# A change to a kernel

A Trainium2 kernel in raw Bass. Each change is traced through the code before it is run; then its result is given, and at the end why.

## The inputs

From the reference program:

~~~python
kernel_name = 'mk_hybrid_d1_jaxref_r8_6d8276'
~~~

The reference program's inputs, by name, type and shape:

~~~text
L0_attn_a_x: float32 [4, 1024, 256]
L0_attn_a_W_rvk: float32 [768, 256]
L0_attn_a_W_out: float32 [256, 256]
L0_attn_a_time_decay: float32 [256]
L0_attn_a_time_first: float32 [256]
L0_attn_b_wq: float32 [256, 256]
L0_attn_b_bq: float32 [256]
L0_attn_b_wk: float32 [256, 256]
L0_attn_b_bk: float32 [256]
L0_attn_b_wv: float32 [256, 256]
L0_attn_b_bv: float32 [256]
L0_attn_b_wg: float32 [256, 256]
L0_attn_b_bg: float32 [256]
L0_attn_b_wo: float32 [256, 256]
L0_attn_b_bo: float32 [256]
L0_attn_b_gn_w: float32 [256]
L0_attn_b_gn_b: float32 [256]
L0_attn_b_gamma: float32 [16]
L0_ffn_router_w: float32 [256, 64]
L0_ffn_router_bias: float32 [64]
L0_ffn_wg: float32 [64, 256, 64]
L0_ffn_wu: float32 [64, 256, 64]
L0_ffn_wd: float32 [64, 64, 256]
L0_ffn_swg: float32 [2, 256, 256]
L0_ffn_swu: float32 [2, 256, 256]
L0_ffn_swd: float32 [2, 256, 256]
~~~

## The kernel

This version passes the check below. Parts that the changes do not touch are left out, as marked.

~~~python
from contextlib import ExitStack
import concourse.bass as bass
from concourse import mybir
P = 128
F32 = mybir.dt.float32
BF16 = mybir.dt.bfloat16
I32 = mybir.dt.int32
U32 = mybir.dt.uint32
ALU = mybir.AluOpType
ACT = mybir.ActivationFunctionType
AX_X = mybir.AxisListType.X
EPS = 1e-5
# ... lines 13 to 42 left out
class Chain:
    def __init__(self, engine, sem, per_turn=0, turn=0, before=0):
        self.engine, self.sem, self.n = engine, sem, 0
        self.base = per_turn * turn + before
# ... lines 47 to 58 left out
def time_mix(nc, k, x, w_rvk, w_out, time_decay, time_first):
    B, T, C = x.shape
    TB = T // P
    CH = C // P
    N = 512
    BLK = N // P
    HALVES = B * T // N
    UNITS = HALVES * CH
    RING = 4
# ... lines 68 to 75 left out
    first = arena.take(CH)
# ... lines 77 to 102 left out
    with ExitStack() as ctx:
        sem = Sems(nc, ctx, "mix")
# ... lines 105 to 107 left out
        def sums(engine, steps, n):
            b, h, c = place(n)
            i, before = n % RING, slice(h * N, (h + 1) * N)
            engine.wait_ge(sem("pq_ready"), n + 1)
            engine.wait_ge(sem("exp1"), n + 1)
            engine.tensor_tensor(num[:, i, :], wa[:, i, :], p[:, b % 2, c, before], ALU.mult)
            steps.step(engine.tensor_tensor(wa[:, i, :], wa[:, i, :], q[:, b % 2, c, before], ALU.mult))
# ... lines 115 to 129 left out
        def _(act):
            act.dma_start(decay, time_decay.rearrange("(h p) -> p h", p=P), allow_slow_non_contiguous=True)\
                .then_inc(sem("tm"), 16)
            act.dma_start(first, time_first.rearrange("(h p) -> p h", p=P), allow_slow_non_contiguous=True)\
# ... lines 134 to 261 left out
        def _(dve):
# ... lines 263 to 270 left out
            def leads():
# ... lines 272 to 275 left out
                steps.link(dve.tensor_tensor(lead, first, decay, ALU.subtract))
# ... lines 277 to 289 left out
            def differences(n):
                _, h, c = place(n)
                before, after = slice(h * N, (h + 1) * N), slice(h * N + 1, (h + 1) * N + 1)
# ... lines 293 to 296 left out
                dve.scalar_tensor_tensor(delta[:, n % RING, :], pk[:, :], decay[:, c:c + 1], o[:, c, before],
# ... lines 298 to 316 left out
                for j in range(2):
                    dve.wait_ge(sem("op_full"), 2 * g + j + 1)
                    tiles = k.res[:, BLK * g + 2 * j:BLK * g + 2 * j + 2, :]
                    dve.tensor_tensor(tiles, tiles, banks[j][:, :].rearrange("p (j c) -> p j c", c=C), ALU.add)\
                        .then_inc(sem("op_read"), 1)
            statistics(0)
            leads()
            statistics(1)
            statistics(2)
            differences(0)
            for n in range(UNITS + 4):
                if n + 1 < UNITS:
                    differences(n + 1)
                if n % 2 == 1 and (n + 5) // 2 < HALVES:
                    statistics((n + 5) // 2)
                if n < UNITS:
                    states(n)
                if n % 2 == 1 and n >= 5:
                    add_output((n - 5) // 2)
                if 2 <= n < UNITS + 2:
                    outputs(n - 2)
                if n == UNITS - 1:
                    sums(dve, steps, n).then_inc(sem("last_sums"), 1)
            dve.wait_ge(sem("op_read"), 2 * HALVES)
class Slots:
    TAIL = 8
    NOWHERE = 32768
    def __init__(self, nc, tokens, width, experts, choices):
        self.tiles = tokens * choices // P + experts
        self.pairs = tokens * choices
        assert self.pairs <= self.NOWHERE
        self.x = [nc.dram_tensor(f"slots_x{turn}", (self.tiles * P, width + tail), F32, kind="Internal").ap()
                  for turn, tail in ((1, 0), (2, self.TAIL))]
        self.y = nc.dram_tensor("slots_y", (self.tiles * P, width), F32, kind="Internal").ap()
        self.y_of = nc.dram_tensor("pairs_y", (self.pairs, width), F32, kind="Internal").ap()
        self.expert = nc.dram_tensor("slots_expert", (self.tiles,), I32, kind="Internal").ap()
class Choices:
    def __init__(self, k, sem, ring, transfers, first=0):
        self.k, self.sem, self.ring, self.transfers, self.first = k, sem, ring, transfers, first
        self.G, self.K = ring.shape[1], ring.shape[2]
# ... lines 357 to 367 stand in the diff
            pool.indirect_dma_start(out=self.ring[:, t % self.G, i, :], in_=self.k.slots.y, out_offset=None,
                                    in_offset=bass.IndirectOffsetOnAxis(ap=self.k.slot[:, t, i:i + 1], axis=0))\
                .then_inc(self.sem(f"in{t % self.G}_{i % 2}"), 16)
    def load(self, sp, t):
        self.free(sp, t)
        rows = self.k.slots.y_of.rearrange("(t p i) d -> t p i d", p=P, i=self.K)
        sp.dma_start(self.ring[:, t % self.G], rows[t]).then_inc(self.sem(f"in{t % self.G}_0"), 16)
    def add_pair(self, dve, pair, turn, place):
        for i in range(self.K):
            self.add_part(dve, pair, turn, place, i)
    def add_part(self, dve, pair, turn, place, i):
        k = self.k
        for j in range(2):
            if i == 0:
                for parity in range(min(self.transfers, 2)):
                    transfers = self.transfers // 2 if self.transfers > 1 else 1
                    dve.wait_ge(self.sem(f"in{place + j}_{parity}"), 16 * transfers * turn + 16 * transfers)
            else:
                dve.wait_ge(self.sem("added"), 2 * self.K * (pair - self.first // 2) + 2 * i + j - 1)
            tile = one_tile(k.res, 2 * pair + j)
            weight = k.gate[:, bass.ds(2 * pair + j, 1), i:i + 1].rearrange("p o i -> p (o i)")
            dve.scalar_tensor_tensor(tile, self.ring[:, place + j, i, :], weight, tile, ALU.mult, ALU.add)\
                .then_inc(self.sem("added"), 1)
    def settled(self, dve, pairs):
        dve.wait_ge(self.sem("added"), 2 * self.K * (pairs - self.first // 2))
def experts(nc, k, phase, turn, scatters, early, sum_tiles, router_w, router_bias, w_gu, w_d, sw_gu, sw_d, out=None):
    NT, D = k.res.shape[1], k.res.shape[2]
    E = router_w.shape[1]
    F = w_d.shape[1]
    K = 4
    KH = D // P
    BLK = 4
    N = BLK * P
    NB = NT // BLK
    SH = sw_d.shape[0] // P
    NX = k.slots.tiles
    slots = k.slots
    x_slots = slots.x[scatters]
    FB = early
    FFN_LATER = range(FB, NB)
    W = x_slots.shape[1]
# ... lines 409 to 420 left out
    ends = arena.take(NB, E)
# ... lines 422 to 431 left out
    rstd = arena.take(NB, BLK)
    offset = arena.take(NB, BLK)
# ... lines 434 to 452 left out
    tile_expert_i = arena.take(2).bitcast(I32)
    sd = arena.take(SH, D)
    rw = arena.take(KH, E)
    bias = arena.take(BLK, E)
    stats = arena.take(BLK, 6)
    moments = arena.take(NB, BLK, 2)
    best = arena.take(BLK, 8)
    which = arena.take(BLK, 8).bitcast(U32)
    choices_of = arena.take(BLK, K)
    xnt += [arena.take(KH, N) for _ in range(TRING - 1)]
    sg = arena.take(2, N)
    sht = arena.take(HRING, N)
    assert arena.at <= k.ZERO_AT
    arena.at = at_experts
    XRING, XTRING, YRING, RING = (8, 2, 4, 8) if scatters else (5, 3, 4, 8)
    HTRING = 3 if scatters else 4
    xin = arena.take(XRING, 2, W)
    xt = arena.take(XTRING, 2 * KH * P)
    weights = arena.take(3, 2, KH, 2 * F)
    sig = arena.take(2, 2 * P)
    ht = arena.take(HTRING, 2 * P)
    wd_pair = arena.take(HTRING, D)
    ytile = arena.take(YRING, 2, D)
    if scatters:
        every_expert = arena.take(NX).bitcast(I32)
        hits = arena.take(4, K)
        target = arena.take(4)
        goes_to = every_expert
    elif out is None:
        assert arena.at <= k.ZERO_AT + 64
    G = 8
    if sum_tiles:
        arena.at = 0
        chosen_y = arena.take(G, K, D)
        late_sgu = arena.take(KH, 2 * SH * P)
        late_sd = arena.take(SH, D)
        late_xn = arena.take(max(len(FFN_LATER), 1), BLK, D)
        late_xnt = arena.take(2, KH * N).rearrange("p r (h n) -> p r h n", n=N)
        GRING, LATE_HRING = 3, 2 * SH
        late_sg = arena.take(GRING, N)
        late_sht = arena.take(LATE_HRING, N)
# ... lines 494 to 499 stand in the diff
        sem = Sems(nc, ctx, phase)
        wide = [ctx.enter_context(nc.psum_tensor(f"{phase}_wide{i}", [P, 2, N], F32)) for i in range(2)]
        narrow = [ctx.enter_context(nc.psum_tensor(f"{phase}_narrow{i}", [P, N], F32)) for i in range(4)]
        tp = narrow[0][:, :]
        down_ps = narrow[1][:, :].rearrange("p (j d) -> p j d", d=D)
        lg = narrow[2][:, 0:BLK * E].rearrange("p (j e) -> p j e", e=E)
        ranks = narrow[3][:, :].rearrange("p (j e) -> p j e", e=E)
        gate_ps = [wide[i][:, 0, :] for i in range(2)]
        up_ps = [wide[i][:, 1, :] for i in range(2)]
        def tp_of(n, h):
            return narrow[1][:, :] if n == 0 and h else tp
        handed = {"slots": sem("slots_handed"), "y": sem("y_handed")}
        def hand_over(engine, what):
            engine.sem_inc(handed[what], 1)
            engine.wait_ge(handed[what], 5)
        def route_sync(sp):
            sp.dma_start(rw, router_w.rearrange("(h p) n -> p h n", p=P)).then_inc(sem("rw"), 16)
            for j in range(BLK):
                sp.dma_start(bias[:, j, :], router_bias.rearrange("(o e) -> o e", o=1).to_broadcast([P, E]))\
                    .then_inc(sem("rw"), 16)
            sp.dma_start(sgu, sw_gu.rearrange("(h p) n -> p h n", p=P)).then_inc(sem("shared_w"), 16)
            sp.dma_start(sd, sw_d.rearrange("(j p) n -> p j n", p=P)).then_inc(sem("shared_w"), 16)
            sp.dma_start(wgu, w_gu.rearrange("(h p) e n -> p h e n", p=P)).then_inc(sem("wgu"), 16)
            def load_down(first, end):
                sp.dma_start(wd[0:F, first:end], w_d[first:end].rearrange("e f d -> f e d")).then_inc(k.wd_in, 16)
            assert XN_END % D == 0 and SGU_END % D == 0
            for n in range(NB):
                if n == NB - 2:
                    sp.wait_ge(sem("tile_expert"), 1)
                    sp.dma_start(slots.expert.rearrange("(p j) -> p j", j=2), tile_expert_i[0:NX // 2])\
                        .then_inc(sem("expert_out"), 16)
                    sp.wait_ge(sem("expert_out"), 16)
                    sp.dma_start(expert_row[0:1], slots.expert.rearrange("(o n) -> o n", o=1)).then_inc(sem("expert_in"), 16)
                if n == NB - 1:
                    sp.wait_ge(sem("gu_full"), SH * FB)
                    load_down(XN_END // D, SGU_END // D)
                    sp.wait_ge(sem("picks_done"), NB)
                    load_down(SGU_END // D, E)
                if n < NB - 1:
                    sp.wait_ge(sem(f"landed{n}"), LANDED)
                    load_down(BLK * n * W // D, BLK * (n + 1) * W // D)
            sp.wait_ge(sem("expert_in"), 16)
            sp.wait_ge(sem("wgu"), 16)
            hand_over(sp, "slots")
        def route_tensor(pe):
            def transposes(n, h):
                pe.wait_ge(sem("xn_done"), BLK * (n + 1))
                if n:
                    pe.wait_ge(sem("tp_read"), KH * n + h)
                for j in range(BLK):
                    last = pe.transpose(tp_of(n, h)[:, j * P:(j + 1) * P], xn[:, BLK * n + j, h * P:(h + 1) * P],
                                        k.ident[:, :])
                last.then_inc(sem("tp_full"), 1)
            def logits(n):
                pe.wait_ge(sem("tp_read"), KH * (n + 1))
                if n:
                    pe.wait_ge(sem("lg_copied"), n)
                for j in range(BLK):
                    for h in range(KH):
                        last = pe.matmul(lg[:, j, :], xnt[n % TRING][:, h, j * P:(j + 1) * P], rw[:, h, :],
                                         start=h == 0, stop=h == KH - 1)
                last.then_inc(sem("lg_full"), 1)
            def rank(n):
                pe.wait_ge(sem("chosen_ready"), n + 1)
                if n:
                    pe.wait_ge(sem("ranks_read"), n)
                pe.matmul(ranks[:, 0:BLK, :], k.tri_bf[:, :], chosen[:, :], start=True, stop=False, skip_group_check=True)
                for back in range(1, BLK):
                    pe.matmul(ranks[:, back:BLK, :], k.ones_bf[:, :], chosen[:, 0:(BLK - back) * E],
                              start=False, stop=back == BLK - 1, skip_group_check=True)
                for j in range(BLK):
                    last = pe.matmul(ranks[:, BLK, :], k.ones_bf[:, :], chosen[:, j * E:(j + 1) * E],
                                     start=j == 0, stop=j == BLK - 1, skip_group_check=True)
                last.then_inc(sem("ranked"), 1)
            def gate_up(n, j):
                q = SH * n + j
                pe.wait_ge(sem("tp_read"), KH * (n + 1))
                if q >= 2:
                    pe.wait_ge(sem("sht_ready"), q - 1)
                for bank, at in ((gate_ps[q % 2], j * P), (up_ps[q % 2], (SH + j) * P)):
                    for h in range(KH):
                        last = pe.matmul(bank[:, :], sgu[:, h, at:at + P], xnt[n % TRING][:, h, :],
                                         start=h == 0, stop=h == KH - 1)
# ... lines 583 to 610 left out
            for n in range(FB):
                a = n + AHEAD
                gate_up(n, 2)
                if a < NB:
                    transposes(a, 0)
                gate_up(n, 3)
                if a < NB:
# ... lines 618 to 620 left out
                if a < NB:
# ... lines 622 to 625 left out
                if a < NB:
                    rank(a)
                down(n, 1)
            pe.wait_ge(sem("tp_full"), KH * NB)
            pe.wait_ge(sem("lg_full"), NB)
            pe.wait_ge(sem("ranked"), NB)
# ... lines 632 to 634 left out
        def route_scalar(act):
# ... lines 636 to 674 left out
            for n in range(FB):
                a = n + AHEAD
                silu(n, 2)
                if a < NB:
                    keep_transposes(a, 0)
                silu(n, 3)
                if a < NB:
                    keep_transposes(a, 1)
                if n + 1 < FB:
                    silu(n + 1, 0)
                if a < NB:
                    keep_logits(a)
                if n + 1 < FB:
                    silu(n + 1, 1)
                if a + 1 < NB:
                    normalise(a + 1)
            act.preload_act_table(ACT.Exp)
            act.wait_ge(sem("gates_shifted"), 1)
            act.activation(gate, gate, ACT.Exp).then_inc(sem("gate_exps"), 1)
            act.wait_ge(sem("xn_done"), BLK * NB)
            act.wait_ge(sem("tp_read"), KH * NB)
            act.wait_ge(sem("lg_copied"), NB)
            act.wait_ge(sem("sg_ready"), SH * FB)
            act.wait_ge(sem("gate_exps"), 1)
            hand_over(act, "slots")
        def route_gpsimd(pool):
            pool.iota(tile_no[0:NX // 2], [[P, 2]], base=0, channel_multiplier=2 * P,
                      allow_small_or_imprecise_dtypes=True).then_inc(sem("tables"), 1)
            powers = Chain(pool, sem("power_steps"))
            def power(first, end):
                pool.wait_ge(sem("var_ready"), end)
                powers.link(pool.tensor_tensor(rstd[:, first:end], rstd[:, first:end],
                                               k.minus_half[:, 0:BLK * (end - first)].rearrange("p (n j) -> p n j", j=BLK),
                                               ALU.pow))
                pool.tensor_tensor(offset[:, first:end], offset[:, first:end], rstd[:, first:end], ALU.mult)\
                    .then_inc(sem("moments_ready"), end - first)
            if scatters:
                pool.iota(xn[:, :, D + K:D + 2 * K], [[K * P, NT], [1, K]], base=-slots.NOWHERE, channel_multiplier=K,
                          allow_small_or_imprecise_dtypes=True).then_inc(sem("tables"), 1)
            power(0, 1)
            power(1, 2)
            power(2, 5)
            pool.wait_ge(k.slots_zeroed, 16 * k.ZEROINGS * (1 + scatters))
            pool.wait_ge(sem("tables"), 2 if scatters else 1)
            for n in range(NB):
                pool.wait_ge(sem("xn_done"), BLK * (n + 1))
                pool.wait_ge(sem("slots_ready"), n + 1)
# ... lines 722 to 727 stand in the diff
                if n == 1:
                    power(5, 8)
            pool.wait_ge(sem("moments_ready"), NB)
            hand_over(pool, "slots")
        def route_vector(dve):
            steps = Chain(dve, sem("steps"))
            def statistics(n):
                for j in range(BLK):
                    steps.step(dve.bn_stats(stats[:, j, :], k.res[:, BLK * n + j, :]))
                steps.settled()
                for j in range(BLK):
                    steps.step(dve.bn_aggr(moments[:, n, j], stats[:, j, :]))
                steps.settled()
                steps.step(dve.tensor_scalar(rstd[:, n], moments[:, n, :, 1], EPS, None, ALU.add))
                steps.link(dve.tensor_scalar(offset[:, n], moments[:, n, :, 0], -1.0, None, ALU.mult))
                dve.sem_inc(sem("var_ready"), 1)
            def normalise_first(first):
                dve.wait_ge(sem("moments_ready"), 1)
                for j in range(first, BLK):
                    dve.tensor_scalar(xn[:, j, 0:D], k.res[:, j, :], rstd[:, 0, j:j + 1], offset[:, 0, j:j + 1],
                                      ALU.mult, ALU.add).then_inc(sem("xn_done"), 1)
            def choose(n):
                hots = hot[n % LRING]
                by_choice = hots.rearrange("p (t i) e -> p t i e", i=K)
                sums = chosen.rearrange("p (t e) -> p t e", e=E)
                dve.wait_ge(sem("lg_full"), n + 1)
                steps.link(dve.tensor_tensor(biased, lg[:, :, :], bias, ALU.add))
                dve.sem_inc(sem("lg_biased"), 1)
                for j in range(BLK):
                    steps.step(dve.max(best[:, j, :], biased[:, j, :]))
                steps.settled()
                for j in range(BLK):
                    steps.step(dve.max_index(which[:, j, :], best[:, j, :], biased[:, j, :]))
                steps.settled()
                choice = xn[:, BLK * n:BLK * (n + 1), D:D + K] if scatters else choices_of
                steps.link(dve.tensor_copy(choice, which[:, :, 0:K]))
                steps.link(dve.tensor_tensor(by_choice,
                                             k.iota64[:, 0:E].unsqueeze(1).unsqueeze(1).to_broadcast([P, BLK, K, E]),
                                             choice.unsqueeze(3).to_broadcast([P, BLK, K, E]), ALU.is_equal))
                steps.link(dve.tensor_tensor(sums, by_choice[:, :, 0, :], by_choice[:, :, 1, :], ALU.add))
                for i in range(2, K):
                    steps.link(dve.tensor_tensor(sums, sums, by_choice[:, :, i, :], ALU.add))
                dve.sem_inc(sem("chosen_ready"), 1)
# ... lines 771 to 832 left out
            def name_pages():
                HALF = NX // 2
                passed = picked.rearrange("p t e -> p (t e)")[0:HALF, 0:NB * E]
# ... lines 836 to 861 left out
            for n in range(FB):
# ... lines 863 to 866 left out
                if a <= NB:
# ... lines 868 to 871 left out
                if a < NB:
# ... lines 873 to 876 left out
                if a < NB:
                    slots_of(a)
                if a == NB - 1:
                    name_pages()
            add_down(FB - 1, 1)
            steps.link(dve.tensor_reduce(gate_max, gate, AX_X, ALU.max))
            steps.link(dve.tensor_tensor(gate, gate, gate_max.unsqueeze(2).to_broadcast([P, NT, K]), ALU.subtract))
            dve.sem_inc(sem("gates_shifted"), 1)
            dve.wait_ge(sem("gate_exps"), 1)
            steps.link(dve.tensor_reduce(gate_sum, gate, AX_X, ALU.add))
            steps.link(dve.reciprocal(gate_sum, gate_sum))
            steps.link(dve.tensor_tensor(gate, gate, gate_sum.unsqueeze(2).to_broadcast([P, NT, K]), ALU.mult))
            dve.wait_ge(sem("sht_ready"), SH * FB)
            dve.wait_ge(sem("down_read"), 2 * FB)
            hand_over(dve, "slots")
        def exp_sem(name):
            return sem("exp_" + name)
        xt_ps, h_ps, y_ps = narrow[0:2], narrow[2:4], wide
        x_v = x_slots.rearrange("(s p t) d -> s p t d", p=P, t=2)
        y_v = slots.y.rearrange("(s p t) d -> s p t d", p=P, t=2)
        NP = NX // 2
        HIDDEN, DOWN = 2, 4
        Y_LANDED = 32 if scatters else 16
        assert NP % RING == 0
        def load_experts(engine, held, first):
            row = expert_row[0:1, 2 * first:2 * (first + RING)]
            _, values = nc.values_load_multi_w_load_instructions(
                row, engines=[engine], min_val=0, max_val=E - 1,
                skip_runtime_bounds_check_because="tile_expert is an index below 64 by its mask")
            for at in range(RING):
                held[first + at] = values[2 * at:2 * at + 2]
        def copy_weights(engine, expert, n, j):
            return engine.tensor_copy(weights[:, n % 3, j], wgu[:, :, bass.ds(expert, 1), :].rearrange("p h o n -> p h (o n)"))
        def down_of(expert):
            return wd[0:F, bass.ds(expert, 1), :].rearrange("p o n -> p (o n)")
        def experts_sync(sp):
            def load(n):
                if n >= XRING:
                    sp.wait_ge(exp_sem("xt_full"), n - XRING + 1)
                    if scatters:
                        sp.wait_ge(exp_sem("targets"), (n - XRING) // 2 + 1)
                sp.dma_start(xin[:, n % XRING], x_v[n]).then_inc(exp_sem(f"x_in{n % XRING}"), 16)
            def store(n):
                sp.wait_ge(exp_sem("y_kept"), n + 1)
                sp.dma_start(y_v[n], ytile[:, n % YRING]).then_inc(exp_sem(f"y_out{n % YRING}"), 16)
            sp.wait_ge(sem(f"landed{NB - 1}"), LANDED)
            load(0)
            load(1)
            if scatters:
                sp.dma_start(every_expert, slots.expert.rearrange("(o n) -> o n", o=1).to_broadcast([P, NX]))\
                    .then_inc(exp_sem("every_expert"), 16)
            for n in range(2, XRING):
                load(n)
            first, end = BLK * (NB - 1) * W // D, BLK * NB * W // D
            sp.dma_start(wd[0:F, first:end], w_d[first:end].rearrange("e f d -> f e d")).then_inc(k.wd_in, 16)
            if scatters:
                for n in range(XRING, NP):
                    load(n)
            else:
                for s in range(NP + DOWN):
                    if s + XRING < NP:
                        load(s + XRING)
                    if s >= DOWN:
                        store(s - DOWN)
            hand_over(sp, "y")
        def experts_tensor(pe):
            def transposes(n):
                pe.wait_ge(exp_sem(f"x_in{n % XRING}"), 16 * (n // XRING + 1))
                if n >= 2:
                    pe.wait_ge(exp_sem("xt_read"), n - 1)
                for j in range(2):
                    for h in range(KH):
                        last = pe.transpose(xt_ps[n % 2][:, (j * KH + h) * P:(j * KH + h + 1) * P],
                                            xin[:, n % XRING, j, h * P:(h + 1) * P], k.ident[:, :])
                last.then_inc(exp_sem("xt_full"), 1)
            def hidden(n):
                pe.wait_ge(exp_sem("weights_ready"), 2 * (n + 1))
                pe.wait_ge(exp_sem("xt_read"), n + 1)
                if n >= 2:
                    pe.wait_ge(exp_sem("ht_ready"), n - 1)
                for j in range(2):
                    for h in range(KH):
                        last = pe.matmul(h_ps[n % 2][:, j * P:(j + 1) * P], weights[:, n % 3, j, h, :],
                                         xt[:, n % XTRING, (j * KH + h) * P:(j * KH + h + 1) * P],
                                         start=h == 0, stop=h == KH - 1)
                last.then_inc(exp_sem("h_full"), 1)
            def down(n):
                pe.wait_ge(exp_sem("ht_ready"), n + 1)
                for j in range(2):
# ... lines 966 to 986 left out
            pe.wait_ge(exp_sem("y_full"), NP)
            hand_over(pe, "y")
        def experts_scalar(act):
            act.preload_act_table(ACT.Silu)
            held = {}
            load_experts(mybir.EngineType.Activation, held, 0)
            def keep_xt(n):
                act.wait_ge(exp_sem("xt_full"), n + 1)
                if n >= XTRING:
                    act.wait_ge(exp_sem("h_full"), n - XTRING + 1)
                act.activation(xt[:, n % XTRING], xt_ps[n % 2][:, :], ACT.Copy).then_inc(exp_sem("xt_read"), 1)
            def silu(n):
                act.wait_ge(exp_sem("h_full"), n + 1)
                if n >= 2:
                    act.wait_ge(exp_sem("ht_ready"), n - 1)
                act.activation(sig[F:2 * F, n % 2], h_ps[n % 2][0:F, 0:2 * P], ACT.Silu).then_inc(exp_sem("sig_ready"), 1)
            def stage_down(n):
                if n == 0:
                    act.wait_ge(k.wd_in, 16 * WD_LOADS * turn)
                if n and n % RING == 0:
                    load_experts(mybir.EngineType.Activation, held, n)
                if n >= HTRING:
                    act.wait_ge(exp_sem("y_full"), n - HTRING + 1)
                for j in range(0 if scatters else 1, 2):
                    act.activation(wd_pair[j * F:(j + 1) * F, n % HTRING, :], down_of(held[n][j]), ACT.Copy)\
                        .then_inc(exp_sem(f"wd_ready{j}"), 1)
            for s in range(NP + HIDDEN):
                if s < NP:
                    keep_xt(s)
                if s >= HIDDEN:
                    silu(s - HIDDEN)
                    stage_down(s - HIDDEN)
            act.wait_ge(exp_sem("xt_read"), NP)
            act.wait_ge(exp_sem("sig_ready"), NP)
            act.wait_ge(exp_sem("wd_ready1"), NP)
            if scatters:
                act.wait_ge(exp_sem("wd_ready0"), NP)
            hand_over(act, "y")
        def experts_gpsimd(pool):
            if scatters:
                for n in range(NP):
# ... lines 1028 to 1033 stand in the diff
                            oob_is_err=False, out_offset=bass.IndirectOffsetOnAxis(
                                ap=goes_to[:, 2 * n + j:2 * n + j + 1], axis=0))\
                            .then_inc(exp_sem(f"y_out{n % YRING}"), 16)
                hand_over(pool, "y")
                return
            held = {}
            def gate_up(n):
                if n % RING == 0:
                    load_experts(mybir.EngineType.Pool, held, n)
                if n >= 3:
                    pool.wait_ge(exp_sem("h_full"), n - 2)
                for j in range(2):
                    copy_weights(pool, held[n][j], n, j).then_inc(exp_sem("weights_ready"), 1)
            def stage_down(n):
                if n == 0:
                    pool.wait_ge(k.wd_in, 16 * WD_LOADS * turn)
                if n >= HTRING:
                    pool.wait_ge(exp_sem("y_full"), n - HTRING + 1)
                pool.tensor_copy(wd_pair[0:F, n % HTRING, :], down_of(held[n][0])).then_inc(exp_sem("wd_ready0"), 1)
            for s in range(NP + HIDDEN):
                if s < NP:
                    gate_up(s)
                if s >= HIDDEN:
                    stage_down(s - HIDDEN)
            pool.wait_ge(exp_sem("weights_ready"), 2 * NP)
            pool.wait_ge(exp_sem("wd_ready0"), NP)
            hand_over(pool, "y")
        def experts_vector(dve):
            held = {}
            steps = Chain(dve, exp_sem("target_steps"))
            def gate_up(n):
                if n % RING == 0:
                    load_experts(mybir.EngineType.DVE, held, n)
                if n >= 3:
                    dve.wait_ge(exp_sem("h_full"), n - 2)
                for j in range(2):
                    copy_weights(dve, held[n][j], n, j).then_inc(exp_sem("weights_ready"), 1)
            def find_targets(n):
                for i in range(2):
                    dve.wait_ge(exp_sem(f"x_in{(n + i) % XRING}"), 16 * ((n + i) // XRING + 1))
                tails = xin[:, n % XRING:n % XRING + 2, :, D:].rearrange("p s t d -> p (s t) d")
# ... lines 1075 to 1089 left out
            def keep_y(n):
                dve.wait_ge(exp_sem("y_full"), n + 1)
                if n >= YRING:
                    dve.wait_ge(exp_sem(f"y_out{n % YRING}"), Y_LANDED * (n // YRING))
                dve.tensor_copy(ytile[:, n % YRING], y_ps[n % 2][:, :, 0:D]).then_inc(exp_sem("y_kept"), 1)
# ... lines 1095 to 1118 left out
        choices = Choices(k, sum_sem, chosen_y, 1 if scatters else K)
# ... lines 1120 to 1122 left out
        def sum_sync(sp):
# ... lines 1124 to 1126 left out
            if scatters:
                for place in range(YRING):
                    sp.wait_ge(exp_sem(f"y_out{place}"), Y_LANDED * NP // YRING)
                for t in range(sum_tiles):
                    choices.load(sp, t)
            if out is not None:
                view = out.rearrange("b (t p) c -> p (b t) c", p=P)
                for n in range(NB):
# ... lines 1135 to 1137 left out
                sp.wait_ge(sum_sem("stored"), 16 * NB)
# ... lines 1139 to 1189 left out
            def normalise(m):
                n = FB + m
                for j in range(BLK):
                    last = act.activation(late_xn[:, m, j, :], k.res[:, BLK * n + j, :], ACT.Identity,
                                          bias=offset[:, n, j:j + 1], scale=rstd[:, n, j:j + 1])
                last.then_inc(sum_sem("xn_done"), 1)
            def keep_transposes(m, h):
                act.wait_ge(sum_sem("tp_full"), KH * m + h + 1)
                if m >= 2:
                    act.wait_ge(sum_sem("gu_full"), SH * (m - 1))
                act.activation(late_xnt[:, m % 2, h, :], tp[:, :], ACT.Copy).then_inc(sum_sem("tp_read"), 1)
            def silu(q):
                act.wait_ge(sum_sem("gu_full"), q + 1)
                if q >= GRING:
                    act.wait_ge(sum_sem("sht_ready"), q - GRING + 1)
                act.activation(late_sg[:, q % GRING, :], late_gate_ps[q % GRING][:, :], ACT.Silu).then_inc(sum_sem("sg_ready"), 1)
            normalise(0)
            for m in range(1, LATE):
                if m <= 2:
                    keep_transposes(m - 1, 0)
                    keep_transposes(m - 1, 1)
                normalise(m)
            if LATE <= 2:
                keep_transposes(LATE - 1, 0)
                keep_transposes(LATE - 1, 1)
            for q in range(SH):
                silu(q)
            for m in range(LATE):
                if m + 1 < LATE:
                    silu(SH * (m + 1))
                    silu(SH * (m + 1) + 1)
                if m + 2 < LATE:
                    keep_transposes(m + 2, 0)
                if m + 1 < LATE:
                    silu(SH * (m + 1) + 2)
                    silu(SH * (m + 1) + 3)
                if m + 2 < LATE:
                    keep_transposes(m + 2, 1)
        def sum_gpsimd(pool):
            if not scatters:
# ... lines 1230 to 1236 stand in the diff
                if q >= LATE_HRING:
                    dve.wait_ge(sum_sem("down_full"), 2 * ((q - LATE_HRING) // SH + 1))
                dve.tensor_tensor(late_sht[:, q % LATE_HRING, :], late_sg[:, q % GRING, :], late_up_ps[q % GRING][:, :], ALU.mult)\
                    .then_inc(sum_sem("sht_ready"), 1)
            def add_choices(pair):
                if pair >= PAIRS * FB:
                    dve.wait_ge(sum_sem("down_read"), pair - PAIRS * FB + 1)
                choices.add_pair(dve, pair, 2 * pair // G, 2 * pair % G)
            def add_down(m, half):
                dve.wait_ge(sum_sem("down_full"), 2 * m + half + 1)
                at = BLK * (FB + m) + 2 * half
                tiles = k.res[:, at:at + 2, :]
                dve.tensor_tensor(tiles, tiles, down_ps[:, :, :], ALU.add).then_inc(sum_sem("down_read"), 1)
            assert FB == 6 and PAIRS == 2
            if scatters:
                for pair in range(SUMMED):
                    add_choices(pair)
                    if 1 <= pair <= SH * LATE:
                        multiply(pair - 1)
                    if pair == 6:
                        add_down(0, 0)
                    if 9 <= pair <= 11:
                        add_down((pair - 8) // 2, (pair - 8) % 2)
            else:
                assert SUMMED == 4
                add_choices(0)
                multiply(0)
                multiply(1)
                add_choices(1)
                for q in range(2, 6):
                    multiply(q)
                add_choices(2)
                add_down(0, 0)
                multiply(6)
                multiply(7)
                add_choices(3)
                add_down(0, 1)
                for half in range(2):
                    add_down(1, half)
        block = ctx.enter_context(nc.Block())
# ... lines 1277 to 1301 left out
def retention(nc, k, w_qk, w_vg, w_o, b_q, b_k, b_vg, b_o, gn_w, gn_b, gamma, batches, zeroes):
    B = batches
    NT, D = k.res.shape[1], k.res.shape[2]
    TB = NT // B
# ... lines 1306 to 1310 left out
    BLK = 4
    N = BLK * P
# ... lines 1313 to 1349 left out
    W = 3 * P + 1
# ... lines 1351 to 1365 left out
    with ExitStack() as ctx:
        sem = Sems(nc, ctx, "ret")
        choices = Choices(k, sem, chosen_y, k.gate.shape[2], first=TB)
# ... lines 1369 to 1381 left out
        def tp_project(b, h, first):
            return h if first else H + TP_TURN * (b - 1) + TB + h
# ... lines 1384 to 1395 left out
        def _(sp):
# ... lines 1397 to 1427 left out
            for pair in range(TB // 2, PAIRS) if zeroes else ():
                sp.wait_ge(sem("added"), 2 * choices.K * (pair + 1 - TB // 2))
# ... lines 1430 to 1432 left out
        def _(pe):
            def transpose_x(b, h, first=False):
                pe.wait_ge(sem("tp_read"), tp_project(b, h, first) + 1)
# ... lines 1436 to 1527 left out
            for h in range(H):
                transpose_x(0, h, first=True)
# ... lines 1530 to 1557 left out
        def _(act):
# ... lines 1559 to 1567 left out
            def copy_xt(b, h, first=False):
                act.wait_ge(sem("tp_full"), tp_project(b, h, first) + 1)
# ... lines 1570 to 1572 left out
                act.wait_ge(sem("tp_read"), tp_project(b, h, first) + 2)
# ... lines 1574 to 1612 left out
            for h in range(H):
                normalise(0, h)
                copy_xt(0, h, first=True)
# ... lines 1616 to 1645 left out
        def _(pool):
            thirds = values.rearrange("p t g (s d) -> p (t g) s d", d=DH)
            pool.memset(thirds[:, :, 1, :], 0.0).then_inc(sem("values_cleared"), 1)
            pool.memset(blocks, 1.0).then_inc(sem("blocks"), 1)
            pool.memset(reverse, 0.0).then_inc(sem("reverse"), 1)
            pool.wait_ge(sem("reverse"), 1)
            pool.affine_select(out=reverse, in_=reverse, compare_op=ALU.not_equal, fill=1.0, base=1 - P,
                               pattern=[[1, P]], channel_multiplier=1).then_inc(sem("reverse"), 1)
            pool.wait_ge(sem("blocks"), 1)
            cells = blocks.rearrange("p (a b) -> p a b", b=DH)
            pool.affine_select(out=cells, in_=cells, compare_op=ALU.is_ge, fill=0.0, base=0,
                               pattern=[[-DH, HC], [0, DH]], channel_multiplier=1).then_inc(sem("blocks"), 1)
            pool.wait_ge(sem("blocks"), 2)
            pool.affine_select(out=cells, in_=cells, compare_op=ALU.is_ge, fill=0.0, base=DH - 1,
                               pattern=[[DH, HC], [0, DH]], channel_multiplier=-1).then_inc(sem("blocks"), 1)
            powers_made = Chain(pool, sem("power_steps"))
            def layernorm_power(n):
                pool.wait_ge(sem("var_ready"), n + 1)
                powers_made.link(pool.tensor_tensor(rstd, rstd, k.minus_half[:, 0:BLK], ALU.pow))
                pool.tensor_tensor(offset, offset, rstd, ALU.mult).then_inc(sem("rstd_ready"), 1)
            def decay_k(b, h):
                pool.wait_ge(sem("pjt_read"), pjt_project(b, h) + 2 * CH)
                for c in range(CH):
                    k4 = kt[:, c, h * N:(h + 1) * N].rearrange("p (j n) -> p j n", n=P)
                    s4 = kst[:, c, h * N:(h + 1) * N].rearrange("p (j n) -> p j n", n=P)
                    pool.tensor_tensor(s4, k4, k_decay[:, c, :].unsqueeze(1).to_broadcast([P, BLK, P]), ALU.mult)\
                        .then_inc(sem("kst_ready"), 1)
            def decay_q(b, h):
                pool.wait_ge(sem("pjt_read"), pjt_project(b, h) + CH)
                for c in range(CH):
                    q4 = qst[:, c, h * N:(h + 1) * N].rearrange("p (j n) -> p j n", n=P)
                    pool.tensor_tensor(q4, q4, q_decay[:, c, :].unsqueeze(1).to_broadcast([P, BLK, P]), ALU.mult)\
                        .then_inc(sem("qst_ready"), 1)
            def add_output_bias(b):
                pool.wait_ge(sem("choices_added"), b + 1)
                tiles = k.res[:, bass.ds(TB * b, TB), :]
                pool.tensor_tensor(tiles, tiles, bias_o.unsqueeze(1).to_broadcast([P, TB, D]), ALU.add)\
                    .then_inc(sem("bias_added"), 1)
            def group_power(b):
                pool.wait_ge(sem("group_var"), b + 1)
                pool.tensor_tensor(group_scale, group_scale, k.minus_half[:, 0:CH], ALU.pow)\
                    .then_inc(sem("group_rstd"), 1)
            layernorm_power(0)
# ... lines 1689 to 1695 stand in the diff
            decay_q(0, 0)
            gather(1, [2, 3])
            decay_k(0, 1)
            decay_q(0, 1)
            pool.wait_ge(sem("blocks"), 3)
            pool.wait_ge(sem("w_o"), 16 * LOADS)
            add_output_bias(0)
            layernorm_power(H)
            gather(1, [4, 5, 6])
            for b in range(B - 1):
                more = b + 2 < B
                gather(b + 1, [7])
                if more:
                    gather(b + 2, range(5))
                layernorm_power(H * (b + 1) + 1)
                decay_k(b + 1, 0)
                add_output_bias(b + 1)
                if more:
                    gather(b + 2, [5])
                    layernorm_power(H * (b + 2))
                group_power(b)
                if more:
                    gather(b + 2, [6])
                pool.wait_ge(sem("gated"), CH * (b + 1))
                decay_q(b + 1, 0)
                decay_k(b + 1, 1)
                decay_q(b + 1, 1)
            group_power(B - 1)
        @block.vector
        def _(dve):
            dve.sem_inc(sem("tp_read"), 1)
            dve.sem_inc(sem("rt_read"), 1)
            dve.sem_inc(sem("up_read"), 1)
            dve.sem_inc(sem("pjv_read"), 2)
            def statistics(b, h, first=False):
                if not first:
                    choices.settled(dve, TB // 2 * b + BLK // 2 * (h + 1))
                if not first or h:
                    dve.wait_ge(sem("xn_ready"), TB * b + BLK * h)
                steps = Chain(dve, sem("ln_steps"), (2 * BLK + 2) * H, b, (2 * BLK + 2) * h)
# ... lines 1736 to 1746 left out
            def add_choices(b, pair):
                choices.add_pair(dve, TB // 2 * b + pair, TB // G * (b - 1) + 2 * pair // G, 2 * pair % G)
# ... lines 1749 to 1825 left out
            statistics(0, 0, first=True)
# ... lines 1827 to 1846 left out
            statistics(0, 1, first=True)
# ... lines 1848 to 1941 left out
def kernel(**inputs):
# ... lines 1943 to 1947 left out
    D = g[a + "x"].shape[-1]
# ... lines 1949 to 1980 left out
~~~

## The check

Each version is built for the chip and then run in the instruction-level simulator with its race detector on. The run must end, and the outputs must be finite and agree with the reference within bounds. A version can fail by a data race, a semaphore race, a deadlock, NaN or inf, wrong values, a read of memory that it has not written, or a refusal by the build. The simulator fills memory that was never written with NaN and refuses most reads of bytes that still belong to an earlier tile.

## Change 1, to the kernel above

~~~diff
--- before.py
+++ after.py
@@ -357,11 +357,11 @@
     def free(self, engine, t):
         if t - self.first >= self.G:
             engine.wait_ge(self.sem("added"), 2 * self.K * ((t - self.first - self.G) // 2 + 1))
-    def gather(self, pool, t, apart=False):
+    def gather(self, pool, t, under_way):
         self.free(pool, t)
         for i in range(self.K):
-            before = self.K * (t - self.first) + i - 2
-            if apart and before >= 0:
+            before = self.K * (t - self.first) + i - under_way
+            if before >= 0:
                 turn, place = divmod(before // self.K, self.G)
                 pool.wait_ge(self.sem(f"in{(self.first + place) % self.G}_{i % 2}"),
                              16 * (self.K // 2 * turn + before % self.K // 2 + 1))
@@ -494,6 +494,7 @@
         assert arena.at <= E * D + 2 * KH * E * F
     AHEAD = 3
     LANDED = 16 * BLK * K
+    UNDER_WAY = 4
     WD_LOADS = NB + 2
     assert 1 <= FB < NB - AHEAD + 2
     with ExitStack() as ctx:
@@ -722,6 +723,9 @@
                 for j in range(BLK):
                     t = BLK * n + j
                     for i in range(K):
+                        before = K * t + i - UNDER_WAY
+                        if before >= 0:
+                            pool.wait_ge(sem(f"landed{before // (BLK * K)}"), 16 * (before % (BLK * K) + 1))
                         pool.indirect_dma_start(out=x_slots, in_=xn[:, t, :], in_offset=None,
                                                 out_offset=bass.IndirectOffsetOnAxis(ap=slot[:, t, i:i + 1], axis=0))\
                             .then_inc(sem(f"landed{n}"), 16)
@@ -1028,6 +1032,8 @@
                     if n % 2 == 0:
                         pool.wait_ge(exp_sem("targets"), n // 2 + 1)
                     pool.wait_ge(exp_sem("y_kept"), n + 1)
+                    if n >= 2:
+                        pool.wait_ge(exp_sem(f"y_out{(n - 2) % YRING}"), Y_LANDED * ((n - 2) // YRING + 1))
                     for j in range(2):
                         pool.indirect_dma_start(
                             out=slots.y_of, in_=ytile[:, n % YRING, j, :], in_offset=None, bounds_check=slots.pairs - 1,
@@ -1230,7 +1236,7 @@
                 for place in range(YRING):
                     pool.wait_ge(exp_sem(f"y_out{place}"), Y_LANDED * NP // YRING)
                 for t in range(sum_tiles):
-                    choices.gather(pool, t)
+                    choices.gather(pool, t, UNDER_WAY)
         def sum_vector(dve):
             def multiply(q):
                 dve.wait_ge(sum_sem("sg_ready"), q + 1)
@@ -1689,7 +1695,7 @@
             layernorm_power(1)
             def gather(b, tiles):
                 for t in tiles:
-                    choices.gather(pool, TB * b + t, apart=True)
+                    choices.gather(pool, TB * b + t, 2)
             gather(1, [0, 1])
             pool.wait_ge(sem("decay"), 16 * 4 * CH)
             decay_k(0, 0)
~~~

### Trace

1. The diff, hunk by hunk.
   - `Choices.gather`: `apart` becomes a required `under_way`. The distance 2 becomes `under_way`, and the wait on `in{tile}_{i % 2}` is made whenever `before >= 0`.
   - `experts`: new constant `UNDER_WAY = 4`.
   - `route_gpsimd`: before each scatter to `x_slots`, a wait on `landed{before // 16}` for `16 * (before % 16 + 1)`.
   - `experts_gpsimd`, with `scatters`: from n = 2, a wait on `y_out{(n - 2) % 4}`.
   - `sum_gpsimd`: `choices.gather(pool, t, UNDER_WAY)`, formerly with no throttle.
   - `retention`: `choices.gather(..., 2)`, formerly `apart=True`.
   No buffer, bank, shape or address changes.

2. Names and scope. `UNDER_WAY` is set in the body of `experts` before `ExitStack`, and both users are functions nested there. `K = 4`, `BLK = 4`, so `LANDED = 16 * 4 * 4 = 256`. Both visible call sites of `gather` supply the new argument. The semaphore names `landed{n}`, `y_out{...}` and `in{...}_{...}` are all used by the printed code before the change. No name or allocation fault shows.

3. Retention. With `under_way = 2`, `before = 4 * (t - first) + i - 2`, exactly the old expression, and `before >= 0` is the old test with `apart` true. Is the wait exact? Take relative tile 0, i = 2: `before = 0`, wait `in{first % G}_0 >= 16`. Transfers 0 and 1 are issued; transfer 1 increments `_1`. Only transfer 0 can supply the 16. At i = 3, `before = 1`, wait `_1 >= 16`; transfer 2, on `_0`, is the other one in flight. At the next tile, i = 0: `before = 2`, wait `_0 >= 32`. Transfer 0 was already waited for, and transfer 3 is on `_1`. Distance 2 with two parities leaves one outstanding transfer per semaphore. This closes: behaviour unchanged.

4. The y scatter. Each n issues two transfers on `y_out{n % 4}`, and `Y_LANDED = 32`. At n = 2 the wait is `y_out0 >= 32`: both of n = 0's transfers and no others. The transfers of n = 1 go to `y_out1`. At n = 6 the wait is `y_out0 >= 64`; n = 0 supplied 32 and n = 4 the rest, and n = 8 is not issued. At the last trip, n = NP - 1, the wait names n = NP - 3, already issued.
   Can it deadlock with `keep_y`? That waits at n = 4 for `y_out0 >= 32`, from transfers issued at n = 0. The pool wait at n = 2 needs only those too. Neither needs a later trip. It closes on `Y_LANDED * ((n - 2) // YRING + 1)`: the full total of every transfer issued so far on that semaphore.

5. The x scatter, liveness first. The first trips have n = 0, t = 0, i = 0..3: `before` is -4..-1, so four transfers are issued with no wait. At t = 1, i = 0: `before = 0`, wait `landed0 >= 16`. At t = 4 (n = 1), i = 0: `before = 12`, wait `landed0 >= 208`, with 16 transfers issued (256). At n = 1, t = 5, i = 0: `before = 16`, wait `landed1 >= 16`. In the last block, n = NB - 1, t = 4 * NB - 1, i = 3: `before = 16 * NB - 5`, remainder 11, wait `landed{NB-1} >= 192`, with 15 transfers issued. Each threshold lies at or below what is already issued, so no deadlock follows.

6. The x scatter, identity of increments. Which transfer meets the wait at t = 1, i = 0? The line
   `pool.indirect_dma_start(out=x_slots, ...).then_inc(sem(f"landed{n}"), 16)`
   ran for transfers 0, 1, 2 and 3, all on `landed0`. The wait asks for 16, while up to 64 can arrive. Transfer 0 alone can supply it, or transfer 1 alone, or a mixture of their separate engine increments. Is there an order on this queue that makes it transfer 0? The Trainium skill, in "DMA: Bandwidth & Descriptors", states that a DMA's 16 increments come from engines that finish independently, and that with two DMAs in flight on one semaphore a wait for 16(k+1) can pass before DMA k has landed. It asks for one semaphore per in-flight slot. All four are issued by the pool, but issuing on one queue does not give a completion order over sixteen engines.
   The wait is therefore reachable by different increments. The same holds in a middle trip: at t = 2, i = 1, `before = 5`, wait `landed0 >= 96`, with transfers 0..8 issued and 5..8 presumed open.

7. Was this ambiguity there before? The printed waits on `landed{n}` were `sp.wait_ge(sem(f"landed{n}"), LANDED)` and the `landed{NB - 1}` one, both for 256, the sum of all sixteen transfers. A full total has only one set of increments that meets it. The new intermediate thresholds are of a different kind.
   Could the ambiguity be harmless? For data, largely yes: no access is released by the new waits except another scatter, whose source rows are not rewritten by it and which had no such wait before. Readers still wait for 256. Hence no wrong value or data race follows from this hunk; what remains is the semaphore race itself, which the check counts as a failure.

8. The summing gather with distance 4. `before = 4 * t + i - 4`, so at t = 1, i = 0 `before = 0` and the wait is `in0_0 >= 16`. Issued on `in0_0` are choices 0 and 2 of tile 0, 32 in total, both possibly in flight. Either can supply the 16. At i = 1 the wait is `in0_1 >= 16`, with choices 1 and 3 open. At i = 2, `before = 2`, `in0_0 >= 32` is a full total and exact. So half the waits carry the same ambiguity. Two parities separate two transfers, not four.
   For t = 9, i = 0: `before = 32`, `divmod(8, 8) = (1, 0)`, wait `in0_0 >= 48`; tile 8's choices 0 and 2 are both issued after tile 0's total of 32. Ambiguous again. The vector engine's own waits in `add_part` are for whole-tile totals (32 per parity and turn), so its data remains guarded. No deadlock, since each threshold is already issued.

9. Weighing. Names, retention and the y scatter close; liveness closes everywhere. The first fault met is in `route_gpsimd` at t = 1, i = 0: `landed0 >= 16` with four transfers incrementing `landed0`. It does not depend on data. The summing gather repeats it later. The remaining doubt is whether the detector orders completions of transfers from one pool queue; the alternation `_{i % 2}` at distance 2 shows the arrangement that avoids needing such an order. The forecast is a semaphore race at the `landed` wait.

Verdict before the run: it fails with a semaphore race (chance of passing: 17 in 100).

### Result

The version failed with a semaphore race.

~~~text
SemaphoreRace: Pool (I-6472) waits for semaphore $109 moe1_landed0 >= 16, which can be met by Pool (I-6460) (incremented it to 16) and also by Pool (I-6469) (incremented it to 64): on hardware the wait may pass after either.
~~~

## Trying a fix

Step 6 found this fault: at t = 1, i = 0, Pool's wait for `moe1_landed0` >= 16 (I-6472) is met by I-6460's increment to 16 or I-6469's to 64. Step 8's summing gather has the same slip. Both need waits for full issued totals.

~~~diff
--- before.py
+++ after.py
@@ -362,8 +362,9 @@
         for i in range(self.K):
             before = self.K * (t - self.first) + i - under_way
-            if before >= 0:
+            if before >= 0 and i % (under_way // 2) == 0:
                 turn, place = divmod(before // self.K, self.G)
-                pool.wait_ge(self.sem(f"in{(self.first + place) % self.G}_{i % 2}"),
-                             16 * (self.K // 2 * turn + before % self.K // 2 + 1))
+                parity = i // (under_way // 2) % 2
+                pool.wait_ge(self.sem(f"in{(self.first + place) % self.G}_{parity}"),
+                             16 * (self.K // 2 * turn + max(before % self.K // 2 + 1, under_way // 2)))
             pool.indirect_dma_start(out=self.ring[:, t % self.G, i, :], in_=self.k.slots.y, out_offset=None,
                                     in_offset=bass.IndirectOffsetOnAxis(ap=self.k.slot[:, t, i:i + 1], axis=0))\
@@ -725,6 +726,6 @@
                     for i in range(K):
                         before = K * t + i - UNDER_WAY
-                        if before >= 0:
-                            pool.wait_ge(sem(f"landed{before // (BLK * K)}"), 16 * (before % (BLK * K) + 1))
+                        if before >= 0 and i % UNDER_WAY == 0:
+                            pool.wait_ge(sem(f"landed{before // (BLK * K)}"), 16 * (before % (BLK * K) + UNDER_WAY))
                         pool.indirect_dma_start(out=x_slots, in_=xn[:, t, :], in_offset=None,
                                                 out_offset=bass.IndirectOffsetOnAxis(ap=slot[:, t, i:i + 1], axis=0))\
~~~

At each later tile's start the scatter waits for 64, 128, 192 or 256 on `landed`, every increment issued there, so at most four are open. The summing gather waits for the previous tile's full parity 0 at i = 0 and parity 1 at i = 2, also leaving at most four. With distance 2 nothing changes. No semaphore is added and every count is already issued, so deadlock is unlikely. A hidden fault elsewhere is the remaining risk. Chance of passing: 88 in 100.

The patched version passed the check.

The run confirms that the two edited hunks and the untouched y hunk build and pass together; neither edit was tested alone, and the patched version was not run on a chip. The patch cures the fault with more order than needed: the x scatter drains all four transfers before issuing four more, so transfer 4 waits for 0 to 3 rather than for 0 alone. That rolling overlap is given up; the limit of four stays. Waits for full issued totals are one remedy and not the only one, against what the try says: semaphores rotated over four transfers would let each wait name one transfer.

## Why change 1 failed

The rule comes from the message and from the Trainium skill's DMA page: the engines of a DMA finish independently, so a partial total on a semaphore shared by transfers in flight does not identify one of them. Before the change the pool made no such wait here, and `sp` waited only for `LANDED`, the sum of all sixteen transfers of a block.

On a chip the wait really is ambiguous. The data is not exposed by it: the wait releases only another scatter, and the failing version's `sp` waits still ask for all 256. Only the limit on individual transfers under way is inexact. Not run on a chip.

The trace in hindsight. Step 6 decided it, and its thresholds, like those of step 5, recount correctly. One example in step 8 is misplaced: `in0_0 >= 48` at t = 9 follows from the formula, but this gather runs only without `scatters`, where `assert SUMMED == 4` and the four calls of `add_choices` cover tiles 0 to 7. The printed code gives no sign that a tile 9 is gathered there. The ambiguity at t = 1 does not need it.

The result settles step 9's doubt for this wait: the detector does not order the increments that these transfers from one pool queue make on `moe1_landed0`. Step 8's second fault, distance 4 over two parities in `sum_gpsimd`, was never reported by a run. The patched version mends it by waiting for the previous tile's full parity totals, so the pass does not show whether that fault alone would have failed. The y scatter wait closed in step 4 is untouched by the patch and passes.

To carry over. When a change adds a wait that throttles DMAs, list every transfer on that semaphore that is not ordered after the wait. A threshold below their full total is safe only if the increments left uncounted are ordered after the counted ones. Transfers in flight together have no such order, so when they are waited for one at a time, the number of rotating semaphores must be at least the number of transfers left under way.
